# A change to a kernel

A Trainium2 kernel in raw Bass. Each change is traced through the code before it is run; then its result is given, and at the end why.

## The inputs

From the reference program:

~~~python
kernel_name = 'mk_xattn_ffn_d1_seqx_r4_293de5'
~~~

The reference program's inputs, by name, type and shape:

~~~text
x: float32 [2, 512, 512]
ctx_2048: float32 [2, 1024, 512]
L0_xattn_Wq: float32 [512, 512]
L0_xattn_bq: float32 [512]
L0_xattn_Wkv: float32 [512, 1024]
L0_xattn_bkv: float32 [1024]
L0_xattn_Wp: float32 [512, 512]
L0_xattn_bp: float32 [512]
L0_ffn_Wg: float32 [8, 512, 512]
L0_ffn_Wu: float32 [8, 512, 512]
L0_ffn_Wd: float32 [8, 512, 512]
L0_ffn_Wr: float32 [512, 8]
L0_ffn_temperature: float32 [1]
~~~

## The kernel

This version passes the check below. Parts that the changes do not touch are left out, as marked.

~~~python
import concourse.bass as bass
from concourse import mybir
from contextlib import ExitStack
import numpy as np
F32, F16, BF16 = mybir.dt.float32, mybir.dt.float16, mybir.dt.bfloat16
I16, I32 = mybir.dt.int16, mybir.dt.int32
ALU = mybir.AluOpType
ACT = mybir.ActivationFunctionType
AX = mybir.AxisListType
P = 128
T, S, D = 1024, 2048, 512
H, HD = 16, 32
HQ = 4
E, F = 8, 512
HALF = T // 2
DK = D // P
QT, KT = T // P, S // P
SG = S // 512
WS = 64.0
PS = 2.0 ** 14
LN255 = float(np.log(255.0))
PASSES = ((0, 0), (0, 1), (1, 0))
LN_EPS = 1e-5
RSQRT_GUESS = 0x5F3759DF
GOLDEN_CENTER = float(1.0 / np.e)
GOLDEN_LOWER = float(0.5 - np.log(4.0 / 3.0))
GOLDEN_UPPER = 0.5
class Steps:
    def __init__(self, engine, sem, base=0, passed=None):
        self.engine, self.sem, self.base, self.n, self.passed = engine, sem, base, 0, passed
    def mark(self, instruction):
        self.n += 1
        instruction.then_inc(self.sem, 1)
    def link(self, instruction):
        self.mark(instruction)
        self.engine.wait_ge(self.sem, self.base + self.n)
        if self.passed:
            self.passed()
def before(k, n):
    return max(k - n, 0) if isinstance(k, int) else k - n
def xattn_moe(nc, A_x, A_ctx, A_wq, A_bq, A_wkv, A_bkv, A_wp, A_bp, A_wg, A_wu, A_wd, A_wr, A_temp, out):
    x_t = A_x.rearrange("b (t p) d -> p (b t) d", p=P)
    ctx_g = A_ctx.rearrange("b (g s p) d -> (b g) p s d", p=P, s=DK)
    wkv_v = A_wkv.rearrange("(c p) n -> p c n", p=P)
    out_rows = out.rearrange("b t d -> (b t) d")
    x1_rows = nc.dram_tensor("x1_rows", (T, 2 * D), F16, kind="Internal").ap()
    w_rows = [w.rearrange("e (c p) n -> e p c n", p=P) for w in (A_wg, A_wu, A_wd)]
    ctx = ExitStack()
    with ctx:
        def sb(name, shape, dt=F32):
            return ctx.enter_context(nc.sbuf_tensor(name, shape, dt))
        def sem(name):
            return ctx.enter_context(nc.semaphore(name))
        keys_region = sb("keys_region", [P, H * S // 4])
# ... lines 55 to 60 left out
        def view(region, at, words, dt, pattern=None, **dims):
            v = region[:, at:at + words]
            if dt != F32:
                v = v.bitcast(dt)
            return v.rearrange(pattern, **dims) if pattern else v
        key_parts = view(keys_region, 0, H * S // 4, F16, "p (h k) -> p h k", h=H // 2)
        q_int = view(query_region, 0, H * T // 4, F16, "p (h q) -> p h q", h=H // 2)
        v_int = view(values_region, 0, KT * D // 2, F16, "p (t d) -> p t d", t=KT)
        tok_T = view(token_region, 0, DK * T, F16, "p (k t) -> p k t", k=2 * DK)
        wkv_raw = view(token_region, 0, DK * 2 * D, F32, "p (c n) -> p c n", c=DK)
        wkv_hl = view(query_region, 0, DK * 2 * D, F16, "p (l c n) -> p l c n", l=2, c=DK)
        v_T = view(spare, 0, DK * S, F32, "p (m k) -> p m k", m=DK)
        wq_hl = view(spare, 8192, 2048, F16, "p (l c n) -> p l c n", l=2, c=DK)
        wp_raw = view(spare, 10240, 2048, F32, "p (c n) -> p c n", c=DK)
        ctx_T = view(work, 0, 8192, F16, "p (g s k t) -> p g s k t", g=SG, s=DK, k=2 * DK)
        ctx_raw = view(work, 8192, 2048, F32, "p (s d) -> p s d", s=DK)
        wq_raw = view(work, 8192, 2048, F32, "p (c n) -> p c n", c=DK)
# ... lines 78 to 86 left out
        q_cut = [view(work, 12288 + 512 * n, 512, F16, "p (h r d) -> p h r d", h=H, r=2) for n in range(2)]
        q_i16 = [view(work, 13312 + 256 * n, 256, I16, "p (h d) -> p h d", h=H) for n in range(2)]
        v_i16 = view(work, 0, DK * S // 2, I16, "p (m k) -> p m k", m=DK)
        v_T_int = view(work, 4096, DK * S // 2, F16, "p (m k) -> p m k", m=DK)
# ... lines 91 to 125 left out
        k_amax, k_step, k_rstep = (sb(n, [P, H]) for n in ("k_amax", "k_step", "k_rstep"))
        v_part = sb("v_part", [P, DK, SG])
        v_amax, v_step, v_rstep, v_fold = (sb(n, [P, DK]) for n in ("v_amax", "v_step", "v_rstep", "v_fold"))
        ln_stats = sb("ln_stats", [P, QT, 6])
# ... lines 130 to 132 left out
        ln_mean = sb("ln_mean", [P, QT])
        q_amax, q_rstep = (sb(n, [P, H]) for n in ("q_amax", "q_rstep"))
        q_quantum = scratch[:, :].rearrange("p (t h) -> p t h", t=QT)
        q_step = sb("q_step", [P, QT, 2, H])
        q_step_now = sb("q_step_now", [P, 2, H])
        ln255 = sb("ln255", [P, 1])
        s_part = sb("s_part", [P, 2, 3])
        s_max = sb("s_max", [P, 2])
        exp_bias = sb("exp_bias", [P, 2])
        p_part = sb("p_part", [P, H, 2])
        p_sum = sb("p_sum", [P, HQ])
        p_rsum = sb("p_rsum", [P, HQ])
        ln1_stats = sb("ln1_stats", [P, 6])
        ln1_mv = sb("ln1_mv", [P, 2])
        ln1_var, ln1_y, ln1_t = (sb(n, [P, 1]) for n in ("ln1_var", "ln1_y", "ln1_t"))
        g_inh, g_dist, g_w, g_zone, g_fb, g_tmp, g_rank = (
            sb(n, [P, QT, E]) for n in ("g_inh", "g_dist", "g_w", "g_zone", "g_fb", "g_tmp", "g_rank"))
        lower_tri = sb("lower_tri", [P, E, E])
        g_sum, g_none, g_has = (sb(n, [P, QT]) for n in ("g_sum", "g_none", "g_has"))
        g_count = sb("g_count", [P, E])
        n_max = sb("n_max", [P, 1], I32)
        ones = sb("ones", [P, P], BF16)
        earlier = sb("earlier", [P, P], BF16)
        slot_row = sb("slot_row", [P, HALF], F16)
        token = sb("token", [P, 3, QT], I32)
        slot_now = sb("slot_now", [P, QT])
        slot_tok_f = sb("slot_tok_f", [P, DK])
        slot_tok = [sb(f"slot_tok{c}", [P, DK], I32) for c in range(2)]
        slot_w = [sb(f"slot_w{c}", [P, DK]) for c in range(2)]
        psum = ctx.enter_context(nc.psum_tensor("psum", [P, 8, 512], F32))
        def bank(b):
            return psum[:, b, :]
        ctx_in, small_in, wq_in, wp_in = (sem(n) for n in ("ctx_in", "small_in", "wq_in", "wp_in"))
        x_in = [sem(f"x_in{n}") for n in range(2)]
        wkv_in = [sem(f"wkv_in{n}") for n in range(2)]
        dve_step, act_step, pool_step = sem("dve_step"), sem("act_step"), sem("pool_step")
        dve_passed = sem("dve_passed")
        const_ready = sem("const_ready")
        wkv_hi, wkv_ready, ctx_hi, ctx_cut, ctxT_in = (
            sem(n) for n in ("wkv_hi", "wkv_ready", "ctx_hi", "ctx_cut", "ctxT_in"))
        bias_in, bias_cut, bias_ready = sem("bias_in"), sem("bias_cut"), sem("bias_ready")
        k_full, k_deq_ready, k_hi = sem("k_full"), sem("k_deq_ready"), sem("k_hi")
        k_out, k_cut_ready, kT_in = ([sem(f"{n}{b}") for b in range(2)] for n in ("k_out", "k_cut_ready", "kT_in"))
        v_full, v_max_done, v_scaled, v_rounded, v_halved, vT_in = (
            sem(n) for n in ("v_full", "v_max_done", "v_scaled", "v_rounded", "v_halved", "vT_in"))
        v_out = [sem(f"v_out{b}") for b in range(2)]
        ln_summed, ln_ready, x_norm_ready, x_hi, x_cut, xT_in, x_biased = (
            sem(n) for n in ("ln_summed", "ln_ready", "x_norm_ready", "x_hi", "x_cut", "xT_in", "x_biased"))
        wq_hi, wq_ready, wp_hi, wp_ready = (
            sem(n) for n in ("wq_hi", "wq_ready", "wp_hi", "wp_ready"))
        q_full = sem("q_full")
        q_out, q_cut_ready, qT_in = ([sem(f"{n}{b}") for b in range(2)] for n in ("q_out", "q_cut_ready", "qT_in"))
        scores_full, max_ready, exp_done = sem("scores_full"), sem("max_ready"), sem("exp_done")
        probs_ready, pv_done = sem("probs_ready"), sem("pv_done")
        probsT_in = [sem(f"probsT_in{b}") for b in range(4)]
        att_ready, att_cut, attT_in = (sem(n) for n in ("att_ready", "att_cut", "attT_in"))
        proj_full, proj_out, x1T_in = (sem(n) for n in ("proj_full", "proj_out", "x1T_in"))
        att_hi, x1_normed, x1_hi, x1_cut = sem("att_hi"), sem("x1_normed"), sem("x1_hi"), sem("x1_cut")
        q_now_ready, x1_stats, pool_passed, x1_summed = (
            sem(n) for n in ("q_now_ready", "x1_stats", "pool_passed", "x1_summed"))
        logits_full = sem("logits_full")
        neg_exp, dist_ready, dist_exp = sem("neg_exp"), sem("dist_ready"), sem("dist_exp")
        tri_ready = sem("tri_ready")
        mask_ready, count_full, n_ready = sem("mask_ready"), sem("count_full"), sem("n_ready")
        w_in = [sem(f"w_in{m}") for m in range(3)]
        w_hi = [sem(f"w_hi{m}") for m in range(3)]
        w_ready = [sem(f"w_ready{m}") for m in range(3)]
        select_ready, list_full, slots_ready = sem("select_ready"), sem("list_full"), sem("slots_ready")
        gathered = [[sem(f"gathered{c}{t}") for t in range(DK)] for c in range(2)]
        selT_in = [sem(f"selT_in{c}") for c in range(2)]
# ... lines 203 to 211 left out
        def _(sp):
            def passed():
                sp.sem_inc(sp_passed, 1)
            def load_ctx(g):
                sp.dma_start(ctx_raw, ctx_g[bass.ds(g, 1)].rearrange("a p s d -> (a p) s d")).then_inc(ctx_in, 16)
            load_ctx(0)
            with nc.allow_non_contiguous_dma("small constants"):
                for row in (0, 32):
                    sp.dma_start(bias_raw[row:row + 1, 0, :], A_bkv[0:D].unsqueeze(0)).then_inc(bias_in, 16)
# ... lines 221 to 224 left out
            def transpose_ctx(g):
                sp.wait_ge(ctx_cut, g + 1)
                passed()
                for t in range(DK):
                    sp.dma_start_transpose(ctx_T[:, bass.ds(g, 1), t].rearrange("p a k t -> p (a k) t"),
                                           ctx_hl[:, t].rearrange("p l d -> p (l d)")).then_inc(ctxT_in, 16)
            def transpose_keys(i, b):
                sp.wait_ge(k_cut_ready[b], i + 1)
                passed()
                sp.dma_start_transpose(key_parts[:, :, bass.ds(i * 2 * P + b * P, P)], k_cut[b].rearrange("p h r d -> p (h r d)")
                                       ).then_inc(kT_in[b], 16)
            def transpose_x(j):
                sp.wait_ge(x_cut, j + 1)
                passed()
                sp.dma_start_transpose(tok_T[:, :, bass.ds(j * P, P)], x_hl.rearrange("p l d -> p (l d)")).then_inc(xT_in, 16)
            def key_pair(i):
                transpose_keys(i, 0)
                transpose_keys(i, 1)
                transpose_x(i)
# ... lines 244 to 263 left out
            for b in range(2):
                sp.wait_ge(kT_in[b], 16 * KT // 2)
            sp.wait_ge(xT_in, 16 * QT)
            sp.wait_ge(x_biased, QT)
            with sp.Fori(0, QT // 2) as i:
# ... lines 269 to 278 left out
            def load_weights(k, e, matrices=range(3)):
                for m in matrices:
                    sp.wait_ge(w_ready[m], k)
                    passed()
                    src = w_rows[m][bass.ds(e, 1)].rearrange("a p c n -> (a p) c n")
                    sp.dma_start(w_raw[m], src).then_inc(w_in[m], 16)
            def transpose_attention(j):
                sp.wait_ge(att_cut, j + 1)
                passed()
                sp.dma_start_transpose(att_T, att_hl.rearrange("p l d -> p (l d)")).then_inc(attT_in, 16)
            def store_rows(j):
                sp.wait_ge(x1_cut, j + 1)
                passed()
                rows = x1_hl.rearrange("p l d -> p (l d)")
                sp.dma_start_transpose(tok_T[:, :, bass.ds(j * P, P)], rows).then_inc(x1T_in, 16)
                sp.dma_start(x1_rows[bass.ds(j * P, P), :], rows).then_inc(rows_stored, 16)
                sp.dma_start(out_rows[bass.ds(j * P, P), :], x1).then_inc(stored, 16)
            def transpose_tile(i, first, after_rows):
                for h in range(H):
                    u = H * i + h
# ... lines 299 to 318 left out
            def transpose_selected(i, par):
                for t in range(DK):
                    sp.wait_ge(gathered[par][t], 16 * i + 16)
                    if t == 0:
                        sp.wait_ge(up_full, DK * before(2 * i + par, 1))
                    passed()
                    sp.dma_start_transpose(x_sel_T[par][:, t], x_sel[par][:, t, :]).then_inc(selT_in[par], 16)
            def experts(k0):
                i0 = k0 // 2
                if k0:
                    load_weights(k0, 0)
                load_weights(k0 + 1, 1)
                transpose_selected(i0, 0)
                with sp.Fori(0, E // 2 - 1) as i:
                    transpose_selected(i + i0, 1)
                    load_weights(2 * i + 2 + k0, 2 * i + 2)
                    transpose_selected(i + 1 + i0, 0)
                    load_weights(2 * i + 3 + k0, 2 * i + 3)
                transpose_selected(E // 2 - 1 + i0, 1)
# ... lines 338 to 344 left out
        def _(pool):
            def passed():
                pool.sem_inc(pool_passed, 1)
# ... lines 348 to 368 left out
            def rsqrt_steps(own, var, y, t):
                own.link(nc.gpsimd.tensor_scalar(var, var, LN_EPS, None, ALU.add))
                own.link(nc.gpsimd.tensor_scalar(y.bitcast(I32), var.bitcast(I32), -0.5, float(RSQRT_GUESS), ALU.mult, ALU.add))
                for _ in range(3):
                    own.link(nc.gpsimd.tensor_tensor(t, y, y, ALU.mult))
                    own.link(nc.gpsimd.tensor_tensor(t, t, var, ALU.mult))
                    own.link(nc.gpsimd.tensor_scalar(t, t, -0.5, 1.5, ALU.mult, ALU.add))
                    own.link(nc.gpsimd.tensor_tensor(y, y, t, ALU.mult))
            def row(j):
                return resid[:, bass.ds(j, 1), :].rearrange("p a d -> p (a d)")
            def keys_low(j):
                for b in range(2):
                    pool.wait_ge(k_hi, 2 * j + b + 1)
                    nc.gpsimd.tensor_tensor(k_cut[b][:, :, 1, :], k_deq[b], k_cut[b][:, :, 0, :], ALU.subtract
                                            ).then_inc(k_cut_ready[b], 1)
            def x_low(j):
                pool.wait_ge(x_hi, j + 1)
                nc.gpsimd.tensor_tensor(x_hl[:, 1, :], x_norm, x_hl[:, 0, :], ALU.subtract).then_inc(x_cut, 1)
                nc.gpsimd.tensor_tensor(row(j), row(j), bp_all, ALU.add).then_inc(x_biased, 1)
# ... lines 388 to 398 left out
            def queries_now(i, second):
                pairs = slice(DK * second, DK * second + DK)
                nc.gpsimd.tensor_copy(q_now[:, pairs, :], q_int[:, pairs, bass.ds(i * P, P)]).then_inc(q_now_ready, 1)
            head = own.n
            norm_steps = 15
            def attention_lo(j):
                pool.wait_ge(att_hi, j + 1)
                nc.gpsimd.tensor_tensor(att_hl[:, 1, :], att, att_hl[:, 0, :], ALU.subtract).then_inc(att_cut, 1)
            def normalise(j):
                pool.wait_ge(x1_stats, j + 1)
                passed()
                own = Steps(pool, pool_step, head + norm_steps * j, passed)
                own.link(nc.gpsimd.tensor_copy(ln1_var[:, :], ln1_mv[:, 1:2]))
                rsqrt_steps(own, ln1_var[:, :], ln1_y[:, :], ln1_t[:, :])
                nc.gpsimd.tensor_scalar(x1_norm, x1, ln1_mv[:, 0:1], ln1_y[:, :], ALU.subtract, ALU.mult).then_inc(x1_normed, 1)
                assert own.n == norm_steps
                pool.wait_ge(x1_hi, j + 1)
                nc.gpsimd.tensor_tensor(x1_hl[:, 1, :], x1_norm, x1_hl[:, 0, :], ALU.subtract).then_inc(x1_cut, 1)
            def next_queries(i, second):
                pool.wait_ge(scores_full, 3 * H * (i - 1) + 3 * (H // 2) * (1 + second))
                passed()
                queries_now(i, second)
# ... lines 421 to 436 left out
            def gather(i, par):
                k = 2 * i + par
                pool.wait_ge(slots_ready, k + 1)
                pool.wait_ge(selT_in[par], 64 * i)
                passed()
                for t in range(DK):
                    nc.gpsimd.indirect_dma_start(
                        x_sel[par][:, t, :], None, x1_rows, bass.IndirectOffsetOnAxis(ap=slot_tok[par][:, t:t + 1], axis=0)
                    ).then_inc(gathered[par][t], 16)
            def scatter(i, par):
                k = 2 * i + par
                for t in range(DK):
                    pool.wait_ge(y_ready[t % 2], 2 * k + t // 2 + 1)
                    pool.wait_ge(y_added[(t - 1) % DK], 16 * k if t == 0 else 16 * k + 16)
                    passed()
                    nc.gpsimd.indirect_dma_start(
                        out_rows, bass.IndirectOffsetOnAxis(ap=slot_tok[par][:, t:t + 1], axis=0), y_out[:, t, :], None,
                        compute_op=ALU.add).then_inc(y_added[t], 16)
# ... lines 455 to 475 left out
        def _(act):
            def ctx_high(g):
                act.wait_ge(ctx_in, 16 * g + 16)
                act.wait_ge(ctxT_in, 64 * g)
                nc.scalar.activation(ctx_hl[:, :, 0, :], ctx_raw, ACT.Copy).then_inc(ctx_hi, 1)
            def wkv_high(n):
                act.wait_ge(wkv_in[n], 16)
                part = slice(n * D, (n + 1) * D)
                nc.scalar.activation(wkv_hl[:, 0, :, part], wkv_raw[:, :, part], ACT.Copy, scale=WS).then_inc(wkv_hi, 1)
            ctx_high(0)
            act.wait_ge(const_ready, 3)
            act.wait_ge(bias_in, 64)
            nc.scalar.activation(bias_hl[0:1, :, :], bias_raw[0:1, :, :], ACT.Copy, scale=WS).then_inc(bias_cut, 1)
            wkv_high(0)
            nc.scalar.activation(bias_hi[32:33, :, :], bias_raw[32:33, :, :], ACT.Copy, scale=WS).then_inc(bias_cut, 1)
            wkv_high(1)
            act.wait_ge(small_in, 64)
            def key_group(g, following):
                for t in range(DK):
                    b = t % 2
# ... lines 496 to 499 left out
                    nc.scalar.activation(v_T[:, t, bass.ds(g * 512, 512)], bank(2 + b), ACT.Identity,
                                         bias=bv_col[:, t:t + 1], scale=1.0 / WS).then_inc(v_out[b], 1)
                    if b:
                        j = 2 * g + t // 2
                        act.wait_ge(x_norm_ready, j + 1)
                        act.wait_ge(xT_in, 16 * j)
                        nc.scalar.activation(x_hl[:, 0, :], x_norm, ACT.Copy).then_inc(x_hi, 1)
                    if t == 0 and following:
# ... lines 508 to 510 left out
            act.wait_ge(wq_in, 16)
            nc.scalar.activation(wq_hl[:, 0], wq_raw, ACT.Copy, scale=WS).then_inc(wq_hi, 1)
            key_group(SG - 1, False)
            act.wait_ge(v_scaled, 2)
            act.wait_ge(wp_in, 16)
            with act.Fori(0, QT // 2) as i:
# ... lines 517 to 522 left out
                for b in range(2):
                    act.wait_ge(q_out[b], i + 1)
                    act.wait_ge(qT_in[b], 16 * i)
                    nc.scalar.activation(q_cut[b], q_i16[b].unsqueeze(2).to_broadcast([P, H, 2, HD]), ACT.Copy
                                         ).then_inc(q_cut_ready[b], 1)
            def cut_weights(k, par, m):
                act.wait_ge(w_in[m], 16 * k + 16)
                nc.scalar.activation(w_hl[par][m][:, 0], w_raw[m], ACT.Copy, scale=WS).then_inc(w_hi[m], 1)
            def cut_attention(j):
                act.wait_ge(att_ready, HQ * j + HQ)
                nc.scalar.activation(att_hl[:, 0, :], att, ACT.Copy).then_inc(att_hi, 1)
            def cut_rows(j):
                act.wait_ge(x1_normed, j + 1)
                act.wait_ge(x1T_in, 16 * j)
                act.wait_ge(rows_stored, 16 * j)
                nc.scalar.activation(x1_hl[:, 0, :], x1_norm, ACT.Copy).then_inc(x1_hi, 1)
            def attention_tile(i, first, after_rows):
                for h in range(H):
                    u = H * i + h
# ... lines 542 to 569 left out
            nc.scalar.activation(g_fb[:, :, :], g_dist[:, :, :], ACT.Exp, scale=-1.0 / 0.3).then_inc(dist_exp, 1)
            def expert(i, par, following):
                k = 2 * i + par
                def hidden_hi(f):
                    act.wait_ge(hidden_ready[f % 2], 2 * k + f // 2 + 1)
                    nc.scalar.activation(hid_T[par][:, 0, f, :], hidden[f % 2], ACT.Copy).then_inc(hid_hi, 1)
                for f in range(DK):
                    act.wait_ge(gate_full, DK * k + f + 1)
                    act.wait_ge(hidden_ready[f % 2], 2 * k + f // 2)
                    nc.scalar.activation(tanh_g[f % 2], bank(f % 2), ACT.Tanh, scale=0.5 / WS).then_inc(tanh_ready, 1)
                    if f:
                        hidden_hi(f - 1)
# ... lines 582 to 592 left out
            def experts(k0):
                i0 = k0 // 2
                if k0:
                    for m in range(3):
                        cut_weights(k0, 0, m)
                with act.Fori(0, E // 2 - 1) as i:
                    expert(i + i0, 0, True)
                    expert(i + i0, 1, True)
                expert(E // 2 - 1 + i0, 0, True)
                expert(E // 2 - 1 + i0, 1, False)
            experts(0)
            act.wait_ge(n_ready, 1)
            with act.If(act.value_load(n_max[0:1, 0:1], min_val=0, max_val=T) > HALF):
                experts(E)
        @block.vector
        def _(dve):
            own = Steps(dve, dve_step)
            def heads(v):
                return v.rearrange("p (h d) -> p h d", h=H)
            def each(v):
                return v.unsqueeze(2).to_broadcast([P, H, HD])
            def ctx_low(g):
                dve.wait_ge(ctx_hi, g + 1)
                nc.vector.tensor_tensor(ctx_hl[:, :, 1, :], ctx_raw, ctx_hl[:, :, 0, :], ALU.subtract).then_inc(ctx_cut, 1)
            def wkv_low(n):
                part = slice(n * D, (n + 1) * D)
                dve.wait_ge(wkv_hi, n + 1)
                nc.vector.scalar_tensor_tensor(wkv_hl[:, 1, :, part], wkv_raw[:, :, part], WS, wkv_hl[:, 0, :, part],
                                               ALU.mult, ALU.subtract).then_inc(wkv_ready, 1)
            ctx_low(0)
            wkv_low(0)
            dve.wait_ge(bias_cut, 2)
            nc.vector.scalar_tensor_tensor(bias_hl[32:33, :, :], bias_raw[32:33, :, :], WS, bias_hi[32:33, :, :],
                                           ALU.mult, ALU.subtract).then_inc(bias_ready, 1)
            wkv_low(1)
            key_steps = 3
            def keys(g, t, own):
                b = t % 2
                dve.wait_ge(k_full, 4 * g + t + 1)
                own.link(nc.vector.tensor_reduce(k_amax[:, :], heads(bank(b)), AX.X, ALU.max, apply_absolute_value=True))
                own.link(nc.vector.tensor_scalar(k_step[:, :], k_amax[:, :], 1.0 / 127.0, WS * 1e-8, ALU.mult, ALU.max))
                own.link(nc.vector.reciprocal(k_rstep[:, :], k_step[:, :]))
                nc.vector.tensor_tensor(k_int[b], heads(bank(b)), each(k_rstep[:, :]), ALU.mult).then_inc(k_out[b], 1)
                dve.wait_ge(k_out[b], 2 * g + t // 2 + 1)
                dve.wait_ge(k_cut_ready[b], 2 * g + t // 2)
                nc.vector.tensor_tensor(k_deq[b], k_int[b], each(k_step[:, :]), ALU.mult).then_inc(k_deq_ready, 1)
                dve.wait_ge(k_deq_ready, 4 * g + t + 1)
            def normalise_x(j):
                row = resid[:, bass.ds(j, 1), :].rearrange("p a d -> p (a d)")
                dve.wait_ge(ln_ready, 1)
                dve.wait_ge(x_cut, j)
                dve.sem_inc(dve_passed, 1)
                nc.vector.tensor_scalar(x_norm, row, ln_mean[:, bass.ds(j, 1)], ln_rstd[:, bass.ds(j, 1)],
                                        ALU.subtract, ALU.mult).then_inc(x_norm_ready, 1)
            def x_statistics(n, own):
                dve.wait_ge(x_in[n], 16)
                for t in range(n * QT // 2, (n + 1) * QT // 2):
                    own.mark(nc.vector.bn_stats(ln_stats[:, t, :], resid[:, t, :]))
                if n == 1:
                    dve.wait_ge(dve_step, own.base + own.n)
                    for t in range(QT):
                        ins = nc.vector.bn_aggr(ln_mv[:, t, :], ln_stats[:, t, :])
                    ins.then_inc(ln_summed, 1)
            def key_group(g, base, following, first=False):
                own = Steps(dve, dve_step, base)
                for t in range(DK):
                    keys(g, t, own)
                    if first and t < 2:
                        x_statistics(t, own)
                    if t == 1 and following:
                        ctx_low(g + 1)
                    if t == (2 if first else 1):
                        normalise_x(2 * g)
                    if t == 3:
                        normalise_x(2 * g + 1)
                for b in range(2):
                    dve.wait_ge(v_out[b], 2 * g + 2)
                dve.sem_inc(v_max_done, 1)
                nc.vector.tensor_reduce(v_part[:, :, bass.ds(g, 1)].rearrange("p m a -> p (m a)"),
                                        v_T[:, :, bass.ds(g * 512, 512)], AX.X, ALU.max, apply_absolute_value=True
                                        ).then_inc(v_max_done, 1)
                return own.n
            head = key_group(0, own.n, True, True) - key_steps * DK
            with dve.Fori(1, SG - 1) as g:
                assert key_group(g, head + key_steps * DK * g, True) == key_steps * DK
            dve.wait_ge(wq_hi, 1)
            nc.vector.scalar_tensor_tensor(wq_hl[:, 1], wq_raw, WS, wq_hl[:, 0], ALU.mult, ALU.subtract).then_inc(wq_ready, 1)
            key_group(SG - 1, head + key_steps * DK * (SG - 1), False)
            own = Steps(dve, dve_step, head + key_steps * DK * SG)
            dve.wait_ge(v_max_done, 2 * SG)
            own.link(nc.vector.tensor_reduce(v_amax[:, :], v_part[:, :, :], AX.X, ALU.max))
            own.link(nc.vector.tensor_scalar(v_step[:, :], v_amax[:, :], 1.0 / 127.0, 1e-8, ALU.mult, ALU.max))
            nc.vector.reciprocal(v_rstep[:, :], v_step[:, :]).then_inc(v_scaled, 1)
            nc.vector.tensor_scalar(v_fold[:, :], v_step[:, :], PS, None, ALU.mult).then_inc(v_scaled, 1)
            dve.wait_ge(small_in, 64)
            own.link(nc.vector.tensor_scalar(wr_hl[:, 0], wr_raw[:, :, :], WS, None, ALU.mult))
            own.mark(nc.vector.scalar_tensor_tensor(wr_hl[:, 1], wr_raw[:, :, :], WS, wr_hl[:, 0], ALU.mult, ALU.subtract))
            own.mark(nc.vector.reciprocal(r_temp[:, :], temp[:, :]))
            q_scale = float(1.0 / np.sqrt(np.float32(HD)))
            query_steps = 3
            head = own.base + own.n
            dve.wait_ge(tri_ready, 5)
            with dve.Fori(0, QT // 2) as i:
                own = Steps(dve, dve_step, head + 2 * query_steps * i)
                for b in range(2):
                    quantum = q_quantum[:, bass.ds(2 * i + b, 1), :].rearrange("p a h -> p (a h)")
                    dve.wait_ge(q_full, 2 * i + b + 1)
                    own.link(nc.vector.tensor_reduce(q_amax[:, :], heads(bank(4 + b)), AX.X, ALU.max, apply_absolute_value=True))
                    own.link(nc.vector.tensor_scalar(quantum, q_amax[:, :], q_scale / WS / 127.0, 1e-8, ALU.mult, ALU.max))
                    dve.sem_inc(dve_passed, 1)
                    own.link(nc.vector.reciprocal(q_rstep[:, :], quantum))
                    dve.wait_ge(q_cut_ready[b], i)
                    nc.vector.scalar_tensor_tensor(q_i16[b], heads(bank(4 + b)), q_scale / WS, each(q_rstep[:, :]),
                                                   ALU.mult, ALU.mult).then_inc(q_out[b], 1)
                    dve.wait_ge(q_out[b], i + 1)
                assert own.n == 2 * query_steps
                dve.wait_ge(v_rounded, i + 1)
                dve.wait_ge(v_scaled, 2)
                dve.sem_inc(dve_passed, 1)
                nc.vector.tensor_copy(v_T_int[:, bass.ds(i, 1), :].rearrange("p a k -> p (a k)"),
                                      v_i16[:, bass.ds(i, 1), :].rearrange("p a k -> p (a k)")).then_inc(v_halved, 1)
                dve.wait_ge(wp_hi, i + 1)
                dve.sem_inc(dve_passed, 1)
                nc.vector.scalar_tensor_tensor(
                    wp_hl[:, 1, bass.ds(i, 1), :].rearrange("p a n -> p (a n)"), wp_raw[:, bass.ds(i, 1), :].rearrange("p a n -> p (a n)"),
                    v_fold[:, bass.ds(i, 1)], wp_hl[:, 0, bass.ds(i, 1), :].rearrange("p a n -> p (a n)"), ALU.mult, ALU.subtract
                ).then_inc(wp_ready, 1)
            own = Steps(dve, dve_step, head + query_steps * QT)
            for n, sign in enumerate((1.0, -1.0)):
                own.mark(nc.vector.tensor_scalar(q_step[:, :, n, :], q_quantum[:, :, :], sign / WS, None, ALU.mult))
            dve.wait_ge(dve_step, own.base + own.n)
            base = own.base + own.n
            def convert(i, h):
                dve.wait_ge(exp_done, 2 * (H * i + h) + 2)
                if h >= 2:
                    dve.wait_ge(probsT_in[(h - 2) % 4], 64 * i + 16 * ((h - 2) // 4 + 1))
                else:
                    dve.wait_ge(probsT_in[(h - 2) % 4], 64 * i)
                nc.vector.tensor_copy(p_half[h % 2], p_int[h % 2]).then_inc(probs_ready, 1)
            def divide(i, n, own):
                these = slice(HQ * n, HQ * n + HQ)
                own.link(nc.vector.tensor_tensor(p_sum[:, :], p_part[:, these, 0], p_part[:, these, 1], ALU.add))
                own.link(nc.vector.reciprocal(p_rsum[:, :], p_sum[:, :]))
                dve.wait_ge(pv_done, H * i + HQ * n + HQ)
                if n == 0:
                    dve.wait_ge(att_cut, i)
                at = (n % 2) * HQ * HD
                nc.vector.tensor_tensor(heads(att)[:, these, :], bank(7)[:, at:at + HQ * HD].rearrange("p (h d) -> p h d", h=HQ),
                                        p_rsum[:, :].unsqueeze(2).to_broadcast([P, HQ, HD]), ALU.mult).then_inc(att_ready, 1)
            def after_attention(j, h, own):
                if h == 3:
                    divide(j, 3, own)
                if h in (11, 15):
                    half = slice(256 * (h == 15), 256 * (h == 15) + 256)
                    if h == 11:
                        dve.wait_ge(stored, 16 * j)
                    dve.wait_ge(proj_full, 2 * j + (h == 15) + 1)
                    link = nc.vector.scalar_tensor_tensor(x1[:, half], bank(7)[:, 256:512], 1.0 / PS,
                                                          resid[:, bass.ds(j, 1), half].rearrange("p a d -> p (a d)"), ALU.mult, ALU.add)
                    link.then_inc(proj_out, 1)
                if h == 15:
                    dve.wait_ge(proj_out, 2 * j + 2)
                    own.link(nc.vector.bn_stats(ln1_stats[:, :], x1))
                    dve.sem_inc(x1_summed, 1)
                    nc.vector.bn_aggr(ln1_mv[:, :], ln1_stats[:, :]).then_inc(x1_stats, 1)
            def cut_weights(k, par, m):
                dve.wait_ge(w_hi[m], k + 1)
                nc.vector.scalar_tensor_tensor(w_hl[par][m][:, 1], w_raw[m], WS, w_hl[par][m][:, 0],
                                               ALU.mult, ALU.subtract).then_inc(w_ready[m], 1)
            def attention_tile(i, base, first):
                own = Steps(dve, dve_step, base)
                for h in range(H):
                    u = H * i + h
                    if h >= 2:
                        convert(i, h - 2)
                    elif not first:
                        convert(i - 1, H + h - 2)
                    if not first:
                        after_attention(i - 1, h, own)
                    if h in (7, 11, 15):
# ... lines 773 to 778 left out
                    dve.wait_ge(scores_full, 3 * u + 1)
                    nc.vector.tensor_reduce(s_part[:, h % 2, 0:1], psum[:, first_bank:first_bank + 2, :], AX.XY, ALU.max)
                    dve.wait_ge(scores_full, 3 * u + 2)
                    nc.vector.tensor_reduce(s_part[:, h % 2, 1:2], bank(first_bank + 2), AX.X, ALU.max)
                    dve.wait_ge(scores_full, 3 * u + 3)
                    own.link(nc.vector.tensor_reduce(s_part[:, h % 2, 2:3], bank(6), AX.X, ALU.max))
                    nc.vector.tensor_reduce(s_max[:, h % 2:h % 2 + 1], s_part[:, h % 2, :], AX.X, ALU.max).then_inc(max_ready, 1)
                return own.n
            base += attention_tile(0, base, True)
            per_tile = H + 2 + 2 * HQ + 1
            with dve.Fori(1, QT) as i:
                assert attention_tile(i, base + per_tile * (i - 1), False) == per_tile
            base += per_tile * (QT - 1)
            own = Steps(dve, dve_step, base)
# ... lines 793 to 811 left out
            def tokens(v):
                return v.unsqueeze(2).to_broadcast([P, QT, E])
# ... lines 814 to 820 left out
            own.link(nc.vector.tensor_scalar(g_dist[:, :, :], g_tmp[:, :, :], -1.0, None, ALU.mult))
            nc.vector.tensor_tensor(g_dist[:, :, :], g_dist[:, :, :], g_tmp[:, :, :], ALU.max).then_inc(dist_ready, 1)
            own.link(nc.vector.tensor_scalar(g_zone[:, :, :], g_inh[:, :, :], GOLDEN_UPPER, None, ALU.is_le))
            own.link(nc.vector.scalar_tensor_tensor(g_zone[:, :, :], g_inh[:, :, :], GOLDEN_LOWER, g_zone[:, :, :],
# ... lines 825 to 864 left out
            own.mark(nc.vector.tensor_copy(g_count[:, :], bank(1)[:, QT * E:QT * E + E]))
            nc.vector.tensor_reduce(n_max[:, :], bank(1)[:, QT * E:QT * E + E], AX.X, ALU.max).then_inc(n_ready, 1)
            own.link(nc.vector.tensor_tensor(g_rank[:, :, :], place, tokens(token[:, 0, :]), ALU.subtract))
            own.link(nc.vector.tensor_tensor(slot, g_count[:, :].unsqueeze(1).to_broadcast([P, QT, E]), g_rank[:, :, :],
# ... lines 869 to 872 left out
            def select_tokens(own, e, first_slot):
                own.link(nc.vector.tensor_scalar(slot_now[:, :], slot[:, :, bass.ds(e, 1)].rearrange("p t a -> p (t a)"),
                                                 float(-first_slot), None, ALU.add))
                for t in range(QT):
                    ins = nc.vector.tensor_scalar(select[:, t, :], slot_row[:, :], slot_now[:, t:t + 1], None, ALU.is_equal)
                ins.then_inc(select_ready, 1)
            def slots(own, i, par):
                k = 2 * i + par
                dve.wait_ge(list_full, k + 1)
                dve.wait_ge(y_added[DK - 1], 16 * before(k, 1))
                parts = bank(7)[:, 0:5 * DK].rearrange("p (s c) -> p s c", c=5)
                own.link(nc.vector.tensor_reduce(slot_tok_f[:, :], parts[:, :, 0:2], AX.X, ALU.add))
                own.mark(nc.vector.tensor_copy(slot_tok[par][:, :], slot_tok_f[:, :]))
                nc.vector.tensor_reduce(slot_w[par][:, :], parts[:, :, 2:5], AX.X, ALU.add).then_inc(slots_ready, 1)
            def expert(i, par, base, e, first_slot, following):
                own = Steps(dve, dve_step, base)
                k = 2 * i + par
                after = (i, 1) if par == 0 else (i + 1, 0)
                def hidden_lo(f):
                    dve.wait_ge(hid_hi, DK * k + f + 1)
                    nc.vector.tensor_tensor(hid_T[par][:, 1, f, :], hidden[f % 2], hid_T[par][:, 0, f, :], ALU.subtract
                                            ).then_inc(hid_cut, 1)
                for f in range(DK):
                    dve.wait_ge(tanh_ready, DK * k + f + 1)
                    own.link(nc.vector.scalar_tensor_tensor(gate_1[f % 2], tanh_g[f % 2], 1.0, bank(f % 2), ALU.add, ALU.mult))
                    dve.wait_ge(up_full, DK * k + f + 1)
                    dve.wait_ge(hid_cut, DK * k + max(f - 1, 0))
                    nc.vector.scalar_tensor_tensor(hidden[f % 2], gate_1[f % 2], 0.5 / (WS * WS), bank(2 + f % 2), ALU.mult, ALU.mult
                                                   ).then_inc(hidden_ready[f % 2], 1)
                    if f:
                        hidden_lo(f - 1)
                    if following and f == 0:
                        select_tokens(own, e + 1, first_slot)
                    if following and f in (1, 2):
                        cut_weights(k + 1, 1 - par, f - 1)
                    if following and f == 2:
                        slots(own, *after)
                hidden_lo(DK - 1)
                if following:
                    cut_weights(k + 1, 1 - par, 2)
                return own.n
            def experts(k0, first_slot, base):
# ... lines 915 to 922 left out
                n = DK + 3
                with dve.Fori(0, E // 2 - 1) as i:
                    assert expert(i + i0, 0, base + 2 * n * i, 2 * i, first_slot, True) == n
                    assert expert(i + i0, 1, base + 2 * n * i + n, 2 * i + 1, first_slot, True) == n
                base += 2 * n * (E // 2 - 1)
                base += expert(E // 2 - 1 + i0, 0, base, E - 2, first_slot, True)
                base += expert(E // 2 - 1 + i0, 1, base, E - 1, first_slot, False)
                return base
            base = experts(0, 0, own.base + own.n)
            with dve.If(dve.value_load(n_max[0:1, 0:1], min_val=0, max_val=T) > HALF):
                experts(E, HALF, base)
        @block.tensor
        def _(pe):
            def product(out, lhs, rhs, pieces=range(DK), start=True, stop=True):
                terms = [(c, a, b) for c in pieces for a, b in PASSES]
                for n, (c, a, b) in enumerate(terms):
                    ins = nc.tensor.matmul(out, lhs(a, c), rhs(b, c), start=start and n == 0, stop=stop and n == len(terms) - 1)
                return ins
            def add_bias(out, n):
                return nc.tensor.matmul(out, bias_one[0:33, :], bias_hl[0:33, n, :], start=False, stop=True)
            with pe.Fori(0, SG) as g:
                ctx_rows = lambda a, c: ctx_T[:, bass.ds(g, 1), t, a * DK + c, :].rearrange("p a t -> p (a t)")
                ctx_cols = lambda b, c: ctx_T[:, bass.ds(g, 1), :, b * DK + c, :].rearrange("p a s t -> p (a s) t")
                pe.wait_ge(ctxT_in, 64 * g + 64)
                for t in range(DK):
                    b = t % 2
                    pe.wait_ge(wkv_ready, 1)
                    pe.wait_ge(k_out[b], 2 * g + t // 2)
                    product(bank(b), ctx_rows, lambda b, c: wkv_hl[:, b, c, 0:D], stop=False)
                    pe.wait_ge(const_ready, 3)
                    pe.wait_ge(bias_ready, 1)
                    add_bias(bank(b), 0).then_inc(k_full, 1)
                    pe.wait_ge(wkv_ready, 2)
                    pe.wait_ge(v_out[b], 2 * g + t // 2)
                    product(bank(2 + b), lambda a, c: wkv_hl[:, a, c, D + t * P:D + t * P + P], ctx_cols).then_inc(v_full, 1)
            pe.wait_ge(xT_in, 16 * QT)
            pe.wait_ge(wq_ready, 1)
            with pe.Fori(0, QT // 2) as i:
                for n in range(2):
                    pe.wait_ge(q_out[n], i)
                    product(bank(4 + n), lambda a, c: tok_T[:, a * DK + c, bass.ds(i * 2 * P + n * P, P)],
                            lambda b, c: wq_hl[:, b, c, :], stop=False)
                    add_bias(bank(4 + n), 1).then_inc(q_full, 1)
            for b in range(2):
                pe.wait_ge(kT_in[b], 16 * KT // 2)
            def values(i, h, after=False):
                n, at = h // HQ, (h // HQ) % 2 * HQ * HD + h % HQ * HD
                if h % HQ == 0:
                    pe.wait_ge(att_ready, HQ * i + n)
                if h in (8, 12) and after:
                    pe.wait_ge(proj_out, 2 * (i - 1) + h // 4 - 1)
                if not after and h == 0:
                    pe.wait_ge(vT_in, 16 * DK)
                pe.wait_ge(probsT_in[h % 4], 64 * i + 16 * (h // 4 + 1))
                for t in range(KT):
                    ins = nc.tensor.matmul(bank(7)[:, at:at + HD], p_T[h % 4][:, t, :],
                                           v_int[:, t, h * HD:h * HD + HD], start=t == 0, stop=t == KT - 1)
                ins.then_inc(pv_done, 1)
            def after_attention(j, h):
                if 7 <= h <= 14:
                    n = h - 7
                    if n == 0:
                        pe.wait_ge(wp_ready, DK)
                        pe.wait_ge(attT_in, 16 * j + 16)
                    if n % 4 == 0:
                        pe.wait_ge(proj_out, 2 * j + n // 4)
                    ins = product(bank(7)[:, 256 + n % 4 * 64:320 + n % 4 * 64], lambda a, c: att_T[:, a * DK + c, :],
                                  lambda b, c: wp_hl[:, b, c, n * 64:n * 64 + 64])
                    if n % 4 == 3:
                        ins.then_inc(proj_full, 1)
            def scores(i, h, first):
                u = H * i + h
                rows = slice(64 * (h % 2), 64 * (h % 2) + 64)
                if h % (H // 2) == 0:
                    pe.wait_ge(q_now_ready, 2 * i + h // (H // 2) + 1)
                if first and h == 1:
                    for b in range(2):
                        pe.wait_ge(q_out[b], QT // 2)
                if not first or h >= 2:
                    pe.wait_ge(exp_done, 2 * u - 2)
                for piece in range(4):
                    if piece == 3 and (not first or h >= 1):
                        pe.wait_ge(exp_done, 2 * u - 1)
                    ins = nc.tensor.matmul(bank(6 if piece == 3 else 3 * (h % 2) + piece), q_now[rows, h // 2, :],
                                           key_parts[rows, h // 2, piece * 512:piece * 512 + 512], start=True, stop=True)
                    if piece >= 1:
                        ins.then_inc(scores_full, 1)
            def attention_tile(i, first):
                for h in range(H):
                    scores(i, h, first)
                    if h >= 3:
                        values(i, h - 3, not first)
                    elif not first:
                        values(i - 1, h - 3 + H)
                    if not first:
                        after_attention(i - 1, h)
            attention_tile(0, True)
            with pe.Fori(1, QT) as i:
                attention_tile(i, False)
            for h in range(H - 3, H):
                values(QT - 1, h)
# ... lines 1024 to 1027 left out
            for t in range(QT):
                ins = product(bank(0)[:, t * E:t * E + E], lambda a, c: tok_T[:, a * DK + c, t * P:t * P + P],
                              lambda b, c: wr_hl[:, b, c, :])
            ins.then_inc(logits_full, 1)
            pe.wait_ge(mask_ready, 1)
            for t in range(QT + 1):
                for r in range(min(t + 1, QT)):
                    ins = nc.tensor.matmul(bank(1)[:, t * E:t * E + E], (earlier if r == t else ones)[:, :], mask[:, r, :],
                                           start=r == 0, stop=r == min(t, QT - 1))
            ins.then_inc(count_full, 1)
            def list_slots(i, par, e):
                k = 2 * i + par
                pe.wait_ge(select_ready, k + 1)
                pe.wait_ge(slots_ready, k)
                for s in range(DK):
                    for t in range(QT):
                        ins = nc.tensor.matmul(bank(7)[:, 5 * s:5 * s + 5], select[:, t, s * P:s * P + P],
                                               tok_w[:, t, bass.ds(e, 1), :].rearrange("p a c -> p (a c)"),
                                               start=t == 0, stop=t == QT - 1)
                ins.then_inc(list_full, 1)
            def expert(i, par, e, following):
                k = 2 * i + par
                gate, up, down = w_hl[par]
# ... lines 1051 to 1074 left out
            def experts(k0):
                i0 = k0 // 2
                list_slots(i0, 0, 0)
                with pe.Fori(0, E // 2 - 1) as i:
                    expert(i + i0, 0, 2 * i, True)
                    expert(i + i0, 1, 2 * i + 1, True)
                expert(E // 2 - 1 + i0, 0, E - 2, True)
                expert(E // 2 - 1 + i0, 1, E - 1, False)
# ... lines 1083 to 1086 left out
_INS = ['x', 'ctx_2048', 'L0_xattn_Wq', 'L0_xattn_bq', 'L0_xattn_Wkv', 'L0_xattn_bkv', 'L0_xattn_Wp', 'L0_xattn_bp',
        'L0_ffn_Wg', 'L0_ffn_Wu', 'L0_ffn_Wd', 'L0_ffn_Wr', 'L0_ffn_temperature']
def kernel(**inputs):
# ... lines 1090 to 1095 left out
    for name in _INS:
        a = _np.ascontiguousarray(inputs[name])
        arrays[f"in_{name}_dram"] = a
        args.append(nc.dram_tensor(f"in_{name}_dram", a.shape, _mybir.dt.from_np(a.dtype), kind="ExternalInput").ap())
    out = nc.dram_tensor("out_0_dram", (2, 512, 512), _mybir.dt.float32, kind="ExternalOutput").ap()
# ... lines 1101 to 1104 left out
~~~

## The check

Each version is built for the chip and then run in the instruction-level simulator with its race detector on. The run must end, and the outputs must be finite and agree with the reference within bounds. A version can fail by a data race, a semaphore race, a deadlock, NaN or inf, wrong values, a read of memory that it has not written, or a refusal by the build. The simulator fills memory that was never written with NaN and refuses most reads of bytes that still belong to an earlier tile. The race detector takes semaphore waits and drains, with what follows from them, as order. Queue order serves between TensorE's matmuls and transposes, except in the row-tile case below; on another engine it does not order a compute instruction's write after an earlier compute instruction's read, whatever the distance. It also counts as data races, when nothing orders them, two engines on one PSUM bank and 32-partition quadrant, reads included; two matmuls from different row tiles of one tiling mode into one bank and quadrant; and two Pool instructions in which different Q7 cores both read or both write the same 16 partitions, the cores being counted from each operand's start partition. A wait on an engine's compute instruction covers its earlier compute instructions. Most reads of SBUF or PSUM bytes last written under another tensor's name are refused, padding included.

## Change 1, to the kernel above

~~~diff
--- before.py
+++ after.py
@@ -18,6 +18,7 @@
 SG = S // 512
 WS = 64.0
 PS = 2.0 ** 14
+Q_BANKS = (4, 5, 7, 3)
 LN255 = float(np.log(255.0))
 PASSES = ((0, 0), (0, 1), (1, 0))
 LN_EPS = 1e-5
@@ -166,7 +167,7 @@
         x_in = [sem(f"x_in{n}") for n in range(2)]
         wkv_in = [sem(f"wkv_in{n}") for n in range(2)]
         dve_step, act_step, pool_step = sem("dve_step"), sem("act_step"), sem("pool_step")
-        dve_passed = sem("dve_passed")
+        dve_passed, pe_passed = sem("dve_passed"), sem("pe_passed")
         const_ready = sem("const_ready")
         wkv_hi, wkv_ready, ctx_hi, ctx_cut, ctxT_in = (
             sem(n) for n in ("wkv_hi", "wkv_ready", "ctx_hi", "ctx_cut", "ctxT_in"))
@@ -657,10 +658,10 @@
                 own = Steps(dve, dve_step, base)
                 for t in range(DK):
                     keys(g, t, own)
+                    if following and t == (1 if first else 0):
+                        ctx_low(g + 1)
                     if first and t < 2:
                         x_statistics(t, own)
-                    if t == 1 and following:
-                        ctx_low(g + 1)
                     if t == (2 if first else 1):
                         normalise_x(2 * g)
                     if t == 3:
@@ -692,17 +693,18 @@
             query_steps = 3
             head = own.base + own.n
             dve.wait_ge(tri_ready, 5)
-            with dve.Fori(0, QT // 2) as i:
+            def query_pair(i, i2):
                 own = Steps(dve, dve_step, head + 2 * query_steps * i)
                 for b in range(2):
+                    q_bank = bank(Q_BANKS[2 * i2 + b])
                     quantum = q_quantum[:, bass.ds(2 * i + b, 1), :].rearrange("p a h -> p (a h)")
                     dve.wait_ge(q_full, 2 * i + b + 1)
-                    own.link(nc.vector.tensor_reduce(q_amax[:, :], heads(bank(4 + b)), AX.X, ALU.max, apply_absolute_value=True))
+                    own.link(nc.vector.tensor_reduce(q_amax[:, :], heads(q_bank), AX.X, ALU.max, apply_absolute_value=True))
                     own.link(nc.vector.tensor_scalar(quantum, q_amax[:, :], q_scale / WS / 127.0, 1e-8, ALU.mult, ALU.max))
                     dve.sem_inc(dve_passed, 1)
                     own.link(nc.vector.reciprocal(q_rstep[:, :], quantum))
                     dve.wait_ge(q_cut_ready[b], i)
-                    nc.vector.scalar_tensor_tensor(q_i16[b], heads(bank(4 + b)), q_scale / WS, each(q_rstep[:, :]),
+                    nc.vector.scalar_tensor_tensor(q_i16[b], heads(q_bank), q_scale / WS, each(q_rstep[:, :]),
                                                    ALU.mult, ALU.mult).then_inc(q_out[b], 1)
                     dve.wait_ge(q_out[b], i + 1)
                 assert own.n == 2 * query_steps
@@ -717,6 +719,9 @@
                     wp_hl[:, 1, bass.ds(i, 1), :].rearrange("p a n -> p (a n)"), wp_raw[:, bass.ds(i, 1), :].rearrange("p a n -> p (a n)"),
                     v_fold[:, bass.ds(i, 1)], wp_hl[:, 0, bass.ds(i, 1), :].rearrange("p a n -> p (a n)"), ALU.mult, ALU.subtract
                 ).then_inc(wp_ready, 1)
+            with dve.Fori(0, QT // 4) as i:
+                query_pair(2 * i, 0)
+                query_pair(2 * i + 1, 1)
             own = Steps(dve, dve_step, head + query_steps * QT)
             for n, sign in enumerate((1.0, -1.0)):
                 own.mark(nc.vector.tensor_scalar(q_step[:, :, n, :], q_quantum[:, :, :], sign / WS, None, ALU.mult))
@@ -955,14 +960,20 @@
                     pe.wait_ge(wkv_ready, 2)
                     pe.wait_ge(v_out[b], 2 * g + t // 2)
                     product(bank(2 + b), lambda a, c: wkv_hl[:, a, c, D + t * P:D + t * P + P], ctx_cols).then_inc(v_full, 1)
-            pe.wait_ge(xT_in, 16 * QT)
             pe.wait_ge(wq_ready, 1)
-            with pe.Fori(0, QT // 2) as i:
-                for n in range(2):
-                    pe.wait_ge(q_out[n], i)
-                    product(bank(4 + n), lambda a, c: tok_T[:, a * DK + c, bass.ds(i * 2 * P + n * P, P)],
-                            lambda b, c: wq_hl[:, b, c, :], stop=False)
-                    add_bias(bank(4 + n), 1).then_inc(q_full, 1)
+            with pe.Fori(0, QT // 4) as i:
+                for n in range(4):
+                    t = 4 * i + n
+                    if n >= 2:
+                        pe.wait_ge(q_out[n % 2], 2 * i)
+                    if n == 3:
+                        pe.wait_ge(v_out[1], 2 * SG)
+                    pe.wait_ge(xT_in, 16 * t + 16)
+                    pe.sem_inc(pe_passed, 1)
+                    product(bank(Q_BANKS[n]), lambda a, c: tok_T[:, a * DK + c, bass.ds(t * P, P)], lambda b, c: wq_hl[:, b, c, :], stop=False)
+                    add_bias(bank(Q_BANKS[n]), 1).then_inc(q_full, 1)
+                for b in range(2):
+                    pe.wait_ge(q_out[b], 2 * i + 1)
             for b in range(2):
                 pe.wait_ge(kT_in[b], 16 * KT // 2)
             def values(i, h, after=False):
~~~

### Trace

1. Hunks in order.
 - Constant `Q_BANKS = (4, 5, 7, 3)`.
 - One new semaphore, `pe_passed`.
 - `key_group`: `ctx_low(g + 1)` moves ahead, to after `keys(1)` but before `x_statistics(1)` in the first group, and to after `keys(0)` in later ones.
 - `query_pair(i, i2)`: the vector query body, reading bank `Q_BANKS[2 * i2 + b]`.
 - Its loop becomes two trips of two pairs.
 - PE: the wait `xT_in, 16 * QT` is dropped; two trips of four tiles follow, with banks 4, 5, 7, 3, waits on `q_out`, `v_out[1]` and `xT_in`, and a `pe_passed` increment.

2. New names. `pe_passed` is only incremented, by one engine, and nobody waits on it, so no wait can be met by the wrong increment. The printed semaphores stay below the 256 on the core that the Trainium skill's overview gives, of which some are reserved. `t` in the PE function is late-bound by `ctx_rows`, but that lambda is called only inside the first loop, whose own `t` is then current. The new `t = 4 * i + n` is used inside `product`, at once. It closes.

3. Can the moved `ctx_low` deadlock? It needs `ctx_hi >= g + 2`. In `key_group` ACT reaches the lines under `if t == 0 and following` after its `t = 0` work (partly left out). That work needs `k_deq_ready`, given by `keys(0)`, which still precedes the move, and `v_full`, given by PE. PE at t=0 needs `k_out[0] >= 2g` and `v_out[0] >= 2g`, which are counts of the earlier group. So nothing on the printed lines needs `keys(1)`.

4. Does the SP load feeding `ctx_high(g + 1)` need something now later than `ctx_low`? The SP order is left out. In the old order `ctx_low` already stood before `normalise_x(2 * g)`, whose result `transpose_x(2g)` inside `key_pair` awaits. A load placed behind that whole pair would have hung already. The key waits of `transpose_keys` alone are not excluded by print, but no printed line puts the load between them. `ctx_low` touches `ctx_hl` and `ctx_raw` only, takes no step of `own`, and so leaves `own.n` at 3 per tile; the assert `key_steps * DK` = 12 holds.

5. Vector tile numbers. Trip 0: `query_pair(0, 0)` reads tiles 0, 1 in banks 4, 5; `query_pair(1, 1)` reads tiles 2, 3 in banks 7, 3. Trip 1: pairs 2 and 3 read tiles 4, 5 in 4, 5 and 6, 7 in 7, 3. PE writes tile `4 * i + n` into `Q_BANKS[n]`: the same mapping. `own` base is `head + 6 * pair`, giving head, head+6, head+12, head+18, and the closing `head + query_steps * QT` is head+24. The counts agree.

6. `q_full`: PE gives one per tile, in order, and the matmul carrying it finishes after the tile's earlier ones. Vector waits 1, 2, ... 8. PE running up to four tiles ahead merely raises the count, with each bank distinct.

7. Reuse of banks. In trip 0, n=2 and n=3 wait `q_out >= 0`. After the trip `q_out[0], q_out[1] >= 1`, so tiles 0 and 1 were read and banks 4 and 5 may take tiles 4 and 5. In trip 1, n=2 waits `q_out[0] >= 2` (tile 2 read from bank 7) and n=3 waits `q_out[1] >= 2` (tile 3 read from bank 3). Each count matches the reader exactly. The increment rides on the second read, and the earlier reduce is an earlier vector instruction that was linked.

8. Is bank 3 free of ACT's value copies at tile 3? ACT reads `bank(2 + b)` and increments `v_out[b]`: two per group for b=1, over four groups, 8. PE waits `v_out[1] >= 2 * SG` = 8. Closed. Banks 4, 5 and 7 have no printed user in the key phase.

9. What attention inherits. `scores(0, 0)` writes banks 0, 1, 2, 6. The PE end wait `q_out >= 1` stands behind vector's last key group, which waited `v_out >= 8` on both and had read banks 0 and 1. `scores(0, 1)` writes 3, 4, 5 only after `q_out[b] >= QT // 2` = 4, the final count, so tiles 6 and 7 are read. Bank 7 is first written by `values` at h=3, past that wait. No conflict.

10. Is `xT_in >= 16 * t + 16` exact for tile t? ACT's `x_hl` write for j waits `xT_in >= 16 * j`, then `x_hi`, Pool's `x_cut`, and SP's transpose j follow. Transpose j+1 thus cannot be issued before transpose j has posted its full 16. The Trainium skill's DMA page warns that two DMAs in flight on one semaphore can fill each other's count; here only one is in flight. PE reads columns `t*128 .. t*128+127` of `tok_T` while a later transpose writes other columns. Last tile: t=7, wait 128.

11. What did the dropped full wait order besides `tok_T`? Formerly `q_full` implied that all eight x transposes had landed. Now vector may write `q_i16[0]`, and ACT then `q_cut[0]`, with transpose 7 perhaps in flight. Do those views (`work` 12288 to 13824) share bytes with `x_hl`, `x_norm` or the key cuts? Their views are left out, in lines 78 to 86. Vector's part also waits `tri_ready, 5`, whose place in Pool's stream is left out, and ACT's lines before the `q_cut` write are partly left out. No printed line shows an overlap, so this stays the uncertain point.

12. Other aliases. `q_int` lies over `wkv_hl`, but its transpose follows `q_full`, thus PE's completed key products; SP additionally keeps its own `xT_in, 16 * QT` wait. `v_i16` and `v_T_int` lie over `ctx_T`; they are written after `v_scaled`, which stands behind `v_out` 8 and PE's value products, not behind the removed wait. `wq_hl` keeps `wq_ready`.

13. Hang test of the query phase. PE's trip-end wait `q_out >= 1` needs vector pair 0, which needs `q_full` 1 and 2 and `q_cut_ready >= 0`. Trip 1 needs `q_out >= 2`, from pair 1, which needs `q_full` 3 and 4, both already given, and ACT's `q_cut_ready >= 1` after pair 0. The x transposes need no query output. No cycle appears.

14. Weighing: bank, count and order checks close on printed lines. The riskiest new access is PE's early read of a `tok_T` tile, closed by `pe.wait_ge(xT_in, 16 * t + 16)` with serial transposes. The residual risk is a data race through a hidden alias in `work`. The forecast is a pass.

Verdict before the run: it passes the check (chance of passing: 75 in 100).

### Result

The version passed the check.

## Why change 1 passed

A near version failed with a data race:

~~~text
PsumBankConflict: PSUM bank conflict (core 0): DVE READ(psum) and the earlier PE WRITE(psum) both use PSUM bank 6, partitions 0-31, and nothing orders them: the earlier instruction is PE instruction #508 and engine DVE is only synchronized with PE instructions through #491.
Prior Instruction I-5246 :  PE Matmult out=[dt.float32@psum_set+3072:[[4096, 128], [1, 512]]] in=[dt.float16@keys_region_set+1536:[[16384, 64], [1, 512]], dt.float16@work_set+19456:[[27648, 64], [1, 128]]] start_tensor_calc=True stop_tensor_calc=True tile_size=(64, 128) tile_position=(0, 0)  update:S[scores_full]++1
[cut]
~~~

From that version to this one:

~~~diff
--- before.py
+++ after.py
@@ -19,4 +19,5 @@
 WS = 64.0
 PS = 2.0 ** 14
+Q_BANKS = (4, 5, 7, 3)
 LN255 = float(np.log(255.0))
 PASSES = ((0, 0), (0, 1), (1, 0))
@@ -696,5 +697,5 @@
                 own = Steps(dve, dve_step, head + 2 * query_steps * i)
                 for b in range(2):
-                    q_bank = bank(4 + 2 * i2 + b)
+                    q_bank = bank(Q_BANKS[2 * i2 + b])
                     quantum = q_quantum[:, bass.ds(2 * i + b, 1), :].rearrange("p a h -> p (a h)")
                     dve.wait_ge(q_full, 2 * i + b + 1)
@@ -966,8 +967,10 @@
                     if n >= 2:
                         pe.wait_ge(q_out[n % 2], 2 * i)
+                    if n == 3:
+                        pe.wait_ge(v_out[1], 2 * SG)
                     pe.wait_ge(xT_in, 16 * t + 16)
                     pe.sem_inc(pe_passed, 1)
-                    product(bank(4 + n), lambda a, c: tok_T[:, a * DK + c, bass.ds(t * P, P)], lambda b, c: wq_hl[:, b, c, :], stop=False)
-                    add_bias(bank(4 + n), 1).then_inc(q_full, 1)
+                    product(bank(Q_BANKS[n]), lambda a, c: tok_T[:, a * DK + c, bass.ds(t * P, P)], lambda b, c: wq_hl[:, b, c, :], stop=False)
+                    add_bias(bank(Q_BANKS[n]), 1).then_inc(q_full, 1)
                 for b in range(2):
                     pe.wait_ge(q_out[b], 2 * i + 1)
~~~

The easiest place to break is the start of attention. `scores(0, 0, True)` is not held until the queries are drained: `q_out[b] >= QT // 2` (4) is awaited only under `first and h == 1`. Head 0 writes banks 0, 1, 2, and 6 for piece 3. The PE loop's last trip (i = 1) ends at `q_out >= 3`, so tiles 6 and 7 may still be unread.

The near version used `bank(4 + n)`, which puts tile 6 in bank 6. Its message shows PE writing bank 6 at `psum_set+3072` (6 × 512), from key column 1536 and row tile (0, 0): head 0, piece 3. The DVE read is not named, but the counts identify it as `query_pair`'s read of tile 6: the key phase has 400 matmuls and each query tile 13, so #491 ends tile 6 (400 + 7 × 13) and #508 is head 0's fourth matmul. The rule is the checker's, matched by the Trainium skill's PSUM page: two engines on one bank and quadrant need ordering.

`Q_BANKS = (4, 5, 7, 3)` avoids 6. Banks 3, 4 and 5 are first rewritten by head 1, behind the count of 4, and bank 7 by `values` at h = 3. Taking bank 3 instead brings in ACT's copies from it, which `pe.wait_ge(v_out[1], 2 * SG)` (8) closes. Reuse inside the loop is held by `q_out >= 2` for banks 7 and 3, and by the `q_out >= 1` trip-end wait for 4 and 5.

On a chip. No chip run of this version is shown, and a pass in the simulator leaves that open.

The trace in hindsight. The forecast was right. Step 9 decided it: it lists "banks 0, 1, 2, 6" for `scores(0, 0)` and guards banks 3, 4, 5 and 7, but never says that bank 6 is safe because `Q_BANKS` omits it.

Inexact in step 9, though its ordering for banks 0 and 1 holds with either value: "The PE end wait `q_out >= 1`". Before attention the last trip has i = 1, so the wait is 2 * 1 + 1 = 3; 1 is trip 0's value. Even 3 leaves tiles 6 and 7 uncovered.

Step 14 names `xT_in` as the riskiest access; the near run points to the banks instead. Steps 3, 4 and 11 lean on left-out lines. The pass settles, for the simulator, step 11's doubt over aliases in `work` and step 4's over the load order.

To carry over. When a change gives a phase more PSUM banks, check each bank against the next phase's first write to it, and whether the wait before that write counts the last reads of the old phase.
